# A change to a kernel

A Trainium2 kernel in raw Bass. Each change is traced through the code before it is run; then its result is given, and at the end why.

## The inputs

From the reference program:

~~~python
kernel_name = 'mk_decoder_postln_d2_seqx_r8_5637a0'
~~~

The reference program's inputs, by name, type and shape:

~~~text
x: float32 [32, 64, 128]
ctx_1024: float32 [32, 64, 128]
mask_BxS2_bf1: bool [32, 64]
L0_attn_Wq: float32 [128, 128]
L0_attn_bq: float32 [128]
L0_attn_Wk: float32 [128, 128]
L0_attn_bk: float32 [128]
L0_attn_Wv: float32 [128, 128]
L0_attn_bv: float32 [128]
L0_xattn_Wq: float32 [128, 128]
L0_xattn_bq: float32 [128]
L0_xattn_Wk: float32 [128, 128]
L0_xattn_bk: float32 [128]
L0_xattn_Wv: float32 [128, 128]
L0_xattn_bv: float32 [128]
L0_xattn_Wo: float32 [128, 128]
L0_xattn_bo: float32 [128]
L0_ffn_Wq: float32 [128, 128]
L0_ffn_bq: float32 [128]
L0_ffn_Wk: float32 [128, 128]
L0_ffn_bk: float32 [128]
L0_ffn_Wv: float32 [128, 128]
L0_ffn_bv: float32 [128]
L0_ffn_Wo: float32 [128, 128]
L0_ffn_bo: float32 [128]
L0_ffn_Wg: float32 [128, 8]
L0_ffn_bg: float32 [8]
L0_ffn_W1: float32 [8, 128, 512]
L0_ffn_b1: float32 [8, 512]
L0_ffn_W2: float32 [8, 512, 128]
L0_ffn_b2: float32 [8, 128]
L1_attn_w_qkv: float32 [128, 384]
L1_attn_b_qkv: float32 [384]
L1_attn_w_out: float32 [128, 128]
L1_attn_b_out: float32 [128]
L1_xattn_Wq: float32 [128, 128]
L1_xattn_bq: float32 [128]
L1_xattn_Wk: float32 [128, 128]
L1_xattn_bk: float32 [128]
L1_xattn_Wv: float32 [128, 128]
L1_xattn_bv: float32 [128]
L1_xattn_Wo: float32 [128, 128]
L1_xattn_bo: float32 [128]
L1_xattn_g0: float32 [128]
L1_xattn_b0: float32 [128]
L1_xattn_g1: float32 [128]
L1_xattn_b1: float32 [128]
L1_ffn_router_w: float32 [8, 128]
L1_ffn_w_gate: float32 [8, 256, 128]
L1_ffn_w_up: float32 [8, 256, 128]
L1_ffn_w_down: float32 [8, 128, 256]
~~~

## The kernel

This version passes the check below. Parts that the changes do not touch are left out, as marked.

~~~python
from contextlib import ExitStack
import concourse.bass as bass
from concourse import mybir
F32 = mybir.dt.float32
F16 = mybir.dt.float16
BF16 = mybir.dt.bfloat16
U8 = mybir.dt.uint8
ALU = mybir.AluOpType
ACT = mybir.ActivationFunctionType
AX = mybir.AxisListType.X
P = 128
D = 128
SEQ = 64
BATCH = 32
TOKENS = BATCH * SEQ
CHUNK = 512
TILES = CHUNK // P
SEQS = CHUNK // SEQ
SLOTS = 2
# ... lines 20 to 23 left out
GROUPS = 4
# ... lines 25 to 39 left out
W_MHA = {(m, w): 7 + 4 * m + n for m in range(3) for n, w in enumerate("qkvo")}
# ... lines 41 to 55 left out
C_MHA = {(m, w): 4 + 2 * m + n for m in range(3) for n, w in enumerate("qk")}
C_B1 = 10
C_PART = C_B1 + E * D0
NC = C_PART + 2
# ... lines 60 to 69 left out
def schedule():
# ... lines 71 to 74 left out
    def single(a):
        for s in range(SLOTS):
            for w in "qkv":
                yield ("bank", (w, a, s))
            yield ("split", ("v", a, s))
            yield ("split", ("q", a, s))
            yield ("split", ("k", a, s))
        for s in range(SLOTS):
            yield ("bank", ("s", a, s))
        for s in range(SLOTS):
            yield ("split", ("p", a, s))
            yield ("bank", ("pt", a, s))
        for s in range(SLOTS):
            yield ("bank", ("o", a, s))
            if a:
                yield ("split", ("o", a, s))
# ... lines 91 to 100 stand in the diff
        for i in range(VRING):
            yield ("bank", ("mv", m, i))
        for i in range(n + 3):
            if i < n:
                yield ("bank", ("n", m, i, 0))
                yield ("bank", ("n", m, i, 1))
            if 1 <= i <= n:
                yield ("bank", ("mt", m, i - 1))
            if 2 <= i < n + 2:
                for b in range(2):
                    yield ("bank", ("t", m, i - 2, b))
# ... lines 112 to 127 left out
    def ffn(f):
        for s in range(SLOTS):
            yield ("bank", ("g", f, s))
        if f == 0:
            for s in range(SLOTS):
                yield ("bank", ("gt", s))
                yield ("bank", ("gb", s))
        inner = (D0, F1)[f]
        n = SLOTS * E * inner
        for i in range(n + FLAG):
            if i < n:
                yield ("bank", ("up", f, i))
                if f == 1:
                    yield ("bank", ("ga", f, i))
                yield ("ring", ("h", f, i))
# ... lines 143 to 148 stand in the diff
    yield from mha(0)
    yield from tr("x2")
    yield from single(1)
    yield from tr("x3")
    yield from ffn(0)
    yield from tr("x4")
    yield from mha(1)
    yield from tr("x5")
    yield from mha(2)
    yield from tr("x6")
    yield from ffn(1)
FLAG = 3
class Signal:
    def __init__(self, sem, steps, inc=1, base=0):
        self.sem, self.steps, self.inc, self.base = sem, list(steps), inc, base
        self.at = {x: n for n, x in enumerate(self.steps)}
    def after(self, it, step):
        return it * (len(self.steps) * self.inc) + (self.base + (self.at[step] + 1) * self.inc)
    def before(self, it, step):
        return it * (len(self.steps) * self.inc) + (self.base + self.at[step] * self.inc)
def build(nc, t):
# ... lines 170 to 180 left out
    ctx = ExitStack()
    with ctx:
        def sb(name, shape, dt):
            return ctx.enter_context(nc.sbuf_tensor(name, shape, dt))
        def sem(name):
            return ctx.enter_context(nc.semaphore(name))
# ... lines 187 to 189 left out
        cb = sb("cb", [P, NC], F32)
# ... lines 191 to 199 left out
        xs = sb("xs", [P, SLOTS, TILES, D], F32)
        ys = sb("ys", [P, SLOTS, TILES, D], F32)
        os_ = ys[:].rearrange("p s t d -> p s (t d)")
        zs = sb("zs", [P, SLOTS, TILES, D], F32)
        qs = zs[:].rearrange("p s t d -> p s (t d)")
        xt = sb("xt", [P, SLOTS, 2, CHUNK], F16)
        ct = sb("ct", [P, SLOTS, 2, CHUNK], F16)
        qh = sb("qh", [P, SLOTS, 2, CHUNK], F16)
        kh = sb("kh", [P, SLOTS, 2, CHUNK], F16)
        oh = kh
        qstack = sb("qstack", [P, SLOTS, GROUPS, CHUNK], F16)
        kstack = sb("kstack", [P, SLOTS, 2, GROUPS * SEQS, 2, SEQ], F16)
# ... lines 212 to 218 left out
        amask = sb("amask", [P, SLOTS, CHUNK], BF16)
        kmask8 = sb("kmask8", [P, SLOTS, CHUNK], U8)
# ... lines 221 to 225 left out
        gates = sb("gates", [P, SLOTS, TILES, E], F32)
        gw = sb("gw", [P, SLOTS, 12, TILES, E], F32)
        gm = sb("gm", [P, SLOTS, 8, TILES], F32)
        gstack = qstack[:, :, 0].rearrange("p s (t c) -> p s t c", t=TILES)
# ... lines 230 to 236 stand in the diff
        pieces = [(o, min(SW, NW - o)) for o in range(0, NW, SW)]
        consts_in = sem("consts_in")
        stage_in = [sem(f"stage_in{i}") for i in range(2)]
        rot_done, w_hi, w_lo = sem("rot_done"), sem("w_hi"), sem("w_lo")
        small_prep, pool_prep = sem("small_prep"), sem("pool_prep")
        dve_link = sem("dve_link")
        pool_cleared = sem("pool_cleared")
# ... lines 244 to 250 stand in the diff
        acc_full = [Signal(sem(f"acc_full{b}"), accs[b::2]) for b in range(2)]
        acc_read = [Signal(sem(f"acc_read{b}"), accs[b::2], base=1) for b in range(2)]
        hi = Signal(sem("split_hi"), splits)
        from_sbuf = [x for x in splits if x[0] in ("p", "mo") or x[:2] in (("q", 0), ("k", 0), ("mk", 0))]
        lo = Signal(sem("split_lo"), from_sbuf)
        hidden = [r for r in rings if r[0] == "h"]
        r_hi = Signal(sem("ring_hi"), hidden)
        r_lo = Signal(sem("ring_lo"), rings)
# ... lines 259 to 270 stand in the diff
        v_hi = Signal(sem("v_hi"), [(m, i) for m in range(3) for i in range(n_tiles)])
        den_ln = Signal(sem("den_ln"), halves3)
        den_done = Signal(sem("den_reciprocal"), halves3)
        variance = Signal(sem("variance"), pairs(lns))
        rstd_done = Signal(sem("rstd"), pairs(lns))
        normed = Signal(sem("normalised"), pairs(lns[:2] + ["x1"] + lns[2:]))
        masks_ready = Signal(sem("masks_ready"), range(SLOTS))
        gate_in = Signal(sem("gate_shifted"), pairs(range(2)))
        gate_exp = Signal(sem("gate_exp"), pairs(range(2)))
        gate_stack = Signal(sem("gate_stack"), range(SLOTS))
        block = ctx.enter_context(nc.Block())
# ... lines 282 to 285 left out
        def full_sem(name):
            return full_of(name).sem
        def full_value(it, name):
            return full_of(name).after(it, name)
        def read_sem(name):
            return read_of(name).sem
        def read_value(it, name):
            return read_of(name).after(it, name)
# ... lines 294 to 297 left out
        def split_sem(name):
            return lo.sem if name in lo.at else read_sem(name)
        def split_value(it, name):
            return lo.after(it, name) if name in lo.at else read_value(it, name)
        def used_sem(ri):
            r = rings[ri]
            return full_sem(ends[r]) if r in ends else r_used.sem
# ... lines 305 to 310 left out
        def bank_of(name):
            return bank[bank_at[name] % BANKS] if name in bank_at else acc[acc_at[name] % 2]
# ... lines 313 to 325 left out
        single_dst = {"v": qstack, "q": qh, "k": kh, "p": kh, "o": oh}
        @block.sync
        def _(sp):
            zf = zs[:].rearrange("p s t d -> p (s t d)")
            yf = ys[:].rearrange("p s t d -> p (s t d)")
            sp.dma_start(kc[:], t["consts"]).then_inc(consts_in, 16)
            sp.dma_start(cb[:], t["col_bias"]).then_inc(consts_in, 16)
            sp.dma_start(r32[:].rearrange("p r c -> p (r c)")[:, 0:NS], t["consts16"]).then_inc(consts_in, 16)
            sp.dma_start(yf[:, 0:1024], t["row_bias"][:, 0:1024]).then_inc(consts_in, 16)
            sp.dma_start(zf[:, 0:NR - 1024], t["row_bias"][:, 1024:NR]).then_inc(consts_in, 16)
            for n, (o, c) in enumerate(pieces):
# ... lines 337 to 369 stand in the diff
            mm = nc.tensor.matmul
            def prod3(out, left, right, first=True, last=True, check=False):
                mm(out, left(0), right(0), start=first, stop=False, skip_group_check=check)
                mm(out, left(0), right(1), start=False, stop=False, skip_group_check=check)
# ... lines 374 to 378 left out
            def transposed(it, name, src, eye=K_ID):
                pe.wait_ge(free_sem(name), free_value(it, name))
                o = bank_of(name)
                for i in range(TILES):
                    last = nc.tensor.transpose(o[:, i * P:(i + 1) * P], src[:, i, :], kc[:, eye:eye + P])
                last.then_inc(full_sem(name), 1)
            def token_major(it, name, src, s, col, bias, n=D):
# ... lines 386 to 392 left out
                last.then_inc(full_sem(name), 1)
            def feature_major(it, name, col, src, s):
                pe.wait_ge(free_sem(name), free_value(it, name))
                prod3(bank_of(name)[:], weight(col), lambda k: src[:, s, k]).then_inc(full_sem(name), 1)
            def single(it, a, tname):
                for s in range(SLOTS):
                    pe.wait_ge(split_sem(("T", tname, s)), split_value(it, ("T", tname, s)))
# ... lines 400 to 402 left out
                for s in range(SLOTS):
                    pe.wait_ge(split_sem(("k", a, s)), split_value(it, ("k", a, s)))
# ... lines 405 to 408 left out
                    last.then_inc(full_sem(("s", a, s)), 1)
                for s in range(SLOTS):
                    pe.wait_ge(split_sem(("p", a, s)), split_value(it, ("p", a, s)))
# ... lines 412 to 417 left out
                    last.then_inc(full_sem(("pt", a, s)), 1)
                for s in range(SLOTS):
                    pe.wait_ge(read_sem(("pt", a, s)), read_value(it, ("pt", a, s)))
                    pe.wait_ge(free_sem(("o", a, s)), free_value(it, ("o", a, s)))
                    o = bank_of(("o", a, s))
                    for i in range(TILES):
                        v, pt = cols(qstack, s, i * P, P), cols(qh, s, i * P, P)
                        last = prod3(o[:, i * P:(i + 1) * P], *((v, pt) if a else (pt, v)))
                    last.then_inc(full_sem(("o", a, s)), 1)
                if a:
                    for s in range(SLOTS):
                        pe.wait_ge(split_sem(("o", a, s)), split_value(it, ("o", a, s)))
                        token_major(it, ("wo", a, s), oh, s, W_ONE[a, "o"] * D, R_ONE[a, "o"] * D)
            def mha(it, m, tname):
# ... lines 432 to 444 stand in the diff
                        a0 = (i % TILES) * P + b * SEQ
                        for p in range(2):
                            out = o[64 * p:64 * p + 64, b * 64:(b + 1) * 64]
                            prod3(out, cols(src, s, a0, SEQ), weight(W_MHA[m, "v"] * D + 64 * p, 64), last=False)
                            c = R_MHA[m, "v"] * D + 64 * p
                            last = mm(out, ones_rows[:, 0:SEQ], rb[:, c:c + 64], start=False, stop=True)
                    last.then_inc(full_sem(("mv", m, i)), 1)
                def scores(i):
                    s = i // TILES
                    if i % TILES == 0:
                        pe.wait_ge(k_in[s].sem, k_in[s].after(it, m))
                        pe.wait_ge(q_in[s].sem, q_in[s].after(it, m))
                        if m == 0:
                            pe.wait_ge(masks_ready.sem, masks_ready.after(it, s))
                    for hb in range(2):
                        pe.wait_ge(free_sem(("n", m, i, hb)), free_value(it, ("n", m, i, hb)))
                        o = bank_of(("n", m, i, hb))
                        for gi in range(2):
                            for b in range(2):
                                c0 = (i % TILES) * P + b * SEQ
                                g = 2 * hb + gi
                                keys = kstack[:, s, :, g * SEQS + c0 // SEQ].rearrange("p v u k -> p v (u k)")
# ... lines 467 to 470 left out
                        last.then_inc(full_sem(("n", m, i, hb)), 1)
                def maxima_t(i):
# ... lines 473 to 475 left out
                    nc.tensor.transpose(o[:, 0:P], mhl[:, i % 2, :], identb[:]).then_inc(full_sem(("mt", m, i)), 1)
                def scores_t(i):
                    s = i // TILES
                    pe.wait_ge(read_sem(("mt", m, i)), read_value(it, ("mt", m, i)))
                    for b in range(2):
# ... lines 481 to 488 left out
                        last.then_inc(full_sem(("t", m, i, b)), 1)
                def attend(i):
# ... lines 491 to 494 left out
                    pe.wait_ge(read_sem(("mv", m, i)), read_value(it, ("mv", m, i)))
# ... lines 496 to 510 left out
                    if i % 2 == 1:
                        last.then_inc(full_sem(name), 1)
# ... lines 513 to 527 left out
                if m == 2:
                    for s in range(SLOTS):
                        pe.wait_ge(f32_ready.sem, f32_ready.after(it, ("mo", m, s)))
                        transposed(it, ("ot", s), tiled(os_[:, s]), K_PERM)
                    for s in range(SLOTS):
                        pe.wait_ge(normed.sem, normed.after(it, ("la", s)))
                        transposed(it, ("T", "o", s), zs[:, s])
                for s in range(SLOTS):
                    pe.wait_ge(split_sem(("T", "o", s) if m == 2 else ("mo", m, s)), split_value(it, ("T", "o", s) if m == 2 else ("mo", m, s)))
                    token_major(it, ("mw", m, s), xt if m == 2 else oh, s, W_MHA[m, "o"] * D, R_MHA[m, "o"] * D)
            def ffn(it, f, tname):
                for s in range(SLOTS):
                    pe.wait_ge(split_sem(("T", tname, s)), split_value(it, ("T", tname, s)))
                    token_major(it, ("g", f, s), xt, s, W_G1 if f else W_G0, None if f else R_G0, E)
                if f == 0:
                    for s in range(SLOTS):
# ... lines 544 to 548 left out
                        last.then_inc(full_sem(("gt", s)), 1)
                        pe.wait_ge(read_sem(("gt", s)), read_value(it, ("gt", s)))
# ... lines 551 to 554 left out
                        last.then_inc(full_sem(("gb", s)), 1)
# ... lines 556 to 558 left out
                for i in range(n + FLAG):
# ... lines 560 to 564 left out
                    if i >= FLAG:
# ... lines 566 to 576 left out
                        if q % inner == inner - 1:
                            last.then_inc(full_sem(name), 1)
                        else:
                            last.then_inc(r_used.sem, 1)
            pe.wait_ge(small_prep, 1)
            pe.wait_ge(pool_prep, 1)
# ... lines 583 to 591 stand in the diff
                    for s in range(SLOTS):
                        pe.wait_ge(normed.sem, normed.after(it, (after, s)))
                        transposed(it, ("T", name, s), src[:, s])
                input_t("x1", xs, "l0")
                mha(it, 0, "x1")
                input_t("x2", xs, "l1")
                single(it, 1, "x2")
                input_t("x3", zs, "x1")
                ffn(it, 0, "x3")
                input_t("x4", xs, "l2")
                mha(it, 1, "x4")
                input_t("x5", xs, "l3")
# ... lines 604 to 607 left out
        def _(act):
            go = nc.scalar.activation
            def split_hi(it, name, dst, bias=None, f32=None):
                if f32 is None:
                    act.wait_ge(full_sem(name), full_value(it, name))
                    f32 = bank_of(name)[:]
                if bias is None:
                    go(dst, f32, ACT.Copy).then_inc(hi.sem, 1)
                else:
                    go(dst, f32, ACT.Identity, bias=cb[:, bias:bias + 1]).then_inc(hi.sem, 1)
            def transposed_hi(it, name, dst):
                for s in range(SLOTS):
                    split_hi(it, ("T", name, s), dst[:, s, 0])
            def single(it, a):
                for s in range(SLOTS):
                    split_hi(it, ("v", a, s), qstack[:, s, 0])
# ... lines 624 to 629 stand in the diff
                for s in range(SLOTS):
                    act.wait_ge(smax.sem, smax.after(it, (a, s)))
                    for i in range(TILES):
                        tile = os_[:, s, i * P:(i + 1) * P]
                        last = go(tile, tile, ACT.Exp, bias=sm[:, s, 1, i:i + 1], scale=ONE_SCALE[a], accum_out=sm[:, s, 2, i:i + 1])
                    last.then_inc(sexp.sem, 1)
                for s in range(SLOTS):
                    act.wait_ge(f32_ready.sem, f32_ready.after(it, ("p", a, s)))
                    split_hi(it, ("p", a, s), kh[:, s, 0], f32=os_[:, s])
                for s in range(SLOTS):
                    name = ("pt", a, s)
                    act.wait_ge(full_sem(name), full_value(it, name))
                    go(qh[:, s].rearrange("p k t -> p (k t)"), bank_of(name)[:].bitcast(F16), ACT.Copy).then_inc(read_sem(name), 1)
                if a:
                    for s in range(SLOTS):
# ... lines 645 to 654 stand in the diff
                        c = C_MHA[m, "q"]
                        go(qs[:, s], bank_of(("mq", m, s))[:], ACT.Identity, bias=cb[:, c:c + 1])
                    split_hi(it, ("mq", m, s), qh[:, s, 0], bias=C_MHA[m, "q"])
                def place_v(i):
                    name = ("mv", m, i)
                    act.wait_ge(full_sem(name), full_value(it, name))
# ... lines 661 to 667 left out
                for i in range(n_tiles + 3):
                    if 1 <= i <= n_tiles:
                        q = i - 1
                        name = ("mt", m, q)
                        act.wait_ge(full_sem(name), full_value(it, name))
                        if q >= 2:
                            act.wait_ge(full_sem(("t", m, q - 2, 1)), full_value(it, ("t", m, q - 2, 1)))
                        go(mt[:, q % 2, :], bank_of(name)[:].bitcast(BF16)[:, 0:P], ACT.Copy).then_inc(read_sem(name), 1)
                    if 2 <= i < n_tiles + 2:
                        for b in range(2):
                            name = ("t", m, i - 2, b)
                            ri = ring_at[name]
                            act.wait_ge(full_sem(name), full_value(it, name))
# ... lines 681 to 684 left out
                            bias = {"bias": mk_bias[:, s, sq:sq + 1]} if m == 0 else {}
                            go(r32[:, ri % RING, :], bank_of(name)[:], ACT.Exp, scale=MHA_SCALE, **bias)
                            go(rhl[:, ri % RING, 0, :], bank_of(name)[:], ACT.Exp, scale=MHA_SCALE, **bias).then_inc(read_sem(name), 1)
                    if i >= 3 and i - 3 + VRING < n_tiles:
                        place_v(i - 3 + VRING)
                    if i >= 3 and (i - 3) % 2 == 1:
                        h = (i - 3) // 2
                        name = ("pv", m, h)
                        act.wait_ge(full_sem(name), full_value(it, name))
# ... lines 694 to 698 left out
                if m < 2:
                    for s in range(SLOTS):
                        act.wait_ge(f32_ready.sem, f32_ready.after(it, ("mo", m, s)))
                        split_hi(it, ("mo", m, s), oh[:, s, 0], f32=os_[:, s])
                else:
                    for s in range(SLOTS):
                        act.wait_ge(full_sem(("ot", s)), full_value(it, ("ot", s)))
                        go(flat(ys, s), bank_of(("ot", s))[:], ACT.Copy).then_inc(read_sem(("ot", s)), 1)
                    transposed_hi(it, "o", xt)
                    for s in range(SLOTS):
                        name = ("mw", m, s)
                        act.wait_ge(full_sem(name), full_value(it, name))
                        go(flat(ys, s), bank_of(name)[:], ACT.Gelu).then_inc(read_sem(name), 1)
                    nc.scalar.preload_act_table_set(EXP_LN)
            def ffn(it, f):
# ... lines 714 to 719 left out
                if f == 0:
                    for s in range(SLOTS):
                        name = ("gt", s)
                        act.wait_ge(full_sem(name), full_value(it, name))
                        go(gtr[:, s], bank_of(name)[:].bitcast(F16)[:, 0:CHUNK], ACT.Copy).then_inc(read_sem(name), 1)
                n = SLOTS * E * (D0, F1)[f]
                for i in range(n + 1):
                    if i < n:
                        ri = ring_at["h", f, i]
                        name = ("ga" if f else "up", f, i)
                        act.wait_ge(full_sem(name), full_value(it, name))
                        act.wait_ge(r_lo.sem, r_lo.after(it, rings[ri - RING]))
                        if f == 0:
                            c = C_B1 + i % (E * D0)
                            go(r32[:, ri % RING, :], bank_of(name)[:], ACT.Relu, bias=cb[:, c:c + 1]).then_inc(read_sem(name), 1)
                        else:
                            go(r32[:, ri % RING, :], bank_of(name)[:], ACT.Silu).then_inc(read_sem(name), 1)
                    if f == 1 and i >= 1:
                        ri = ring_at["h", f, i - 1]
                        act.wait_ge(read_sem(("up", f, i - 1)), read_value(it, ("up", f, i - 1)))
# ... lines 740 to 742 left out
                act.wait_ge(stage_in[n % 2], 16 * (n // 2 + 1))
                if n == 0:
                    act.wait_ge(rot_done, 1)
                go(w[:, 0, o:o + c], stage[n % 2][:, 0:c], ACT.Copy).then_inc(w_hi, 1)
# ... lines 747 to 752 stand in the diff
                mha(it, 0)
                transposed_hi(it, "x2", xt)
                single(it, 1)
                transposed_hi(it, "x3", xt)
                ffn(it, 0)
                transposed_hi(it, "x4", xt)
                mha(it, 1)
                transposed_hi(it, "x5", xt)
# ... lines 761 to 766 stand in the diff
            def split_lo(it, name, dst, bias=None, f32=None):
                dve.wait_ge(hi.sem, hi.after(it, name))
                if f32 is not None:
                    v.tensor_tensor(dst[:, 1], f32, dst[:, 0], ALU.subtract).then_inc(lo.sem, 1)
                elif bias is None:
                    v.tensor_tensor(dst[:, 1], bank_of(name)[:], dst[:, 0], ALU.subtract).then_inc(read_sem(name), 1)
                else:
                    v.scalar_tensor_tensor(dst[:, 1], bank_of(name)[:], cb[:, bias:bias + 1], dst[:, 0], ALU.add, ALU.subtract).then_inc(read_sem(name), 1)
            def transposed_lo(it, name, dst):
                for s in range(SLOTS):
                    split_lo(it, ("T", name, s), dst[:, s])
            def norm_stats(it, name, s, src):
# ... lines 779 to 782 left out
                dve.sem_inc(aggr_turn, 1)
# ... lines 784 to 787 left out
                v.tensor_scalar(ve[:, s, :], mv[:, s, :, 1], EPS, None, ALU.add).then_inc(variance.sem, 1)
            def norm_apply(it, name, s, src, dst, affine=None):
# ... lines 790 to 792 left out
                if affine is not None:
# ... lines 794 to 796 left out
                    v.tensor_tensor(dst[:, s], dst[:, s], repeat(kc[:, c:c + D], TILES), ALU.mult).then_inc(dve_link, 1)
                    dve.wait_ge(dve_link, link_value(it))
                    last = v.tensor_tensor(dst[:, s], dst[:, s], repeat(kc[:, c + D:c + 2 * D], TILES), ALU.add)
                last.then_inc(normed.sem, 1)
            def residual_norm(it, name, step, res):
                for s in range(SLOTS):
                    dve.wait_ge(full_sem((*step, s)), full_value(it, (*step, s)))
                    sem_ = read_sem((*step, s))
                    v.tensor_tensor(flat(ys, s), bank_of((*step, s))[:], flat(res, s), ALU.add).then_inc(sem_, 1)
                    dve.wait_ge(read_sem((*step, s)), read_value(it, (*step, s)))
# ... lines 807 to 809 left out
            def single(it, a):
                for s in range(SLOTS):
                    if a == 0:
                        for x, dst in (("q", qs), ("k", os_)):
                            dve.wait_ge(full_sem((x, 0, s)), full_value(it, (x, 0, s)))
                            c = C_ONE[0, x]
                            v.scalar_tensor_tensor(tiled(dst[:, s], SEQS), tiled(bank_of((x, 0, s))[:], SEQS), cb[:, c:c + 1],
                                                   repeat(kc[:, K_ROPE:K_ROPE + SEQ], SEQS), ALU.add, ALU.mult).then_inc(read_sem((x, 0, s)), 1)
                            dve.wait_ge(read_sem((x, 0, s)), read_value(it, (x, 0, s)))
                            dve.sem_inc(f32_ready.sem, 1)
# ... lines 820 to 825 left out
                for s in range(SLOTS):
                    name = ("s", a, s)
                    dve.wait_ge(full_sem(name), full_value(it, name))
                    if a == 0:
                        dve.wait_ge(split_sem(("k", a, s)), split_value(it, ("k", a, s)))
                    v.tensor_tensor(tiled(os_[:, s]), tiled(bank_of(name)[:]), repeat(kc[:, K_CROSS:K_CROSS + P], TILES), ALU.add).then_inc(read_sem(name), 1)
                    dve.wait_ge(read_sem(name), read_value(it, name))
                    v.reduce_max(sm[:, s, 0, :], tiled(os_[:, s]), AX).then_inc(dve_link, 1)
                    dve.wait_ge(dve_link, link_value(it))
                    v.tensor_scalar(sm[:, s, 1, :], sm[:, s, 0, :], -ONE_SCALE[a], None, ALU.mult).then_inc(smax.sem, 1)
                for s in range(SLOTS):
# ... lines 837 to 839 left out
                    v.tensor_tensor(tiled(os_[:, s]), tiled(os_[:, s]), spread(sm[:, s, 3, :], P), ALU.mult).then_inc(f32_ready.sem, 1)
# ... lines 841 to 844 left out
                else:
                    for s in range(SLOTS):
                        split_lo(it, ("o", a, s), oh[:, s])
                    for s in range(SLOTS):
                        name = ("wo", a, s)
                        dve.wait_ge(full_sem(name), full_value(it, name))
                        v.tensor_tensor(flat(zs, s), bank_of(name)[:], flat(xs, s), ALU.add).then_inc(read_sem(name), 1)
                        dve.wait_ge(read_sem(name), read_value(it, name))
                        dve.sem_inc(normed.sem, 1)
            def masks(it):
                for s in range(SLOTS):
                    dve.wait_ge(chunk_in[s].sem, chunk_in[s].after(it, "in"))
                    v.tensor_copy(os_[:, s], kmask8[:, s]).then_inc(dve_link, 1)
                    dve.wait_ge(dve_link, link_value(it))
                    v.reduce_max(seq_any[:, s], tiled(os_[:, s], SEQS), AX).then_inc(dve_link, 1)
                    dve.wait_ge(dve_link, link_value(it))
                    v.tensor_tensor(tiled(os_[:, s], SEQS), tiled(os_[:, s], SEQS), spread(seq_any[:, s], SEQ), ALU.subtract).then_inc(dve_link, 1)
                    dve.wait_ge(dve_link, link_value(it))
                    v.tensor_scalar(amask[:, s], os_[:, s], -MASKED / MHA_SCALE, None, ALU.mult)
# ... lines 864 to 880 stand in the diff
                    name = ("mv", m, i)
                    dve.wait_ge(v_hi.sem, v_hi.after(it, (m, i)))
                    for p in range(2):
                        last = v.tensor_tensor(v_dst(i, 1, p), v_src(name, p), v_dst(i, 0, p), ALU.subtract)
                    last.then_inc(read_sem(name), 1)
                def maxima(i):
                    s, ti = i // TILES, i % TILES
                    for hb in range(2):
                        name = ("n", m, i, hb)
                        dve.wait_ge(full_sem(name), full_value(it, name))
                        v.reduce_max(mx[:, s, ti, 8 * hb:8 * hb + 8], tiled(bank_of(name)[:], 8), AX).then_inc(read_sem(name), 1)
                    dve.wait_ge(read_sem(("n", m, i, 1)), read_value(it, ("n", m, i, 1)))
                    if i >= 2:
                        dve.wait_ge(full_sem(("mt", m, i - 2)), full_value(it, ("mt", m, i - 2)))
# ... lines 895 to 899 left out
                for i in range(n_tiles + 3):
# ... lines 901 to 904 left out
                    if i >= 3 and (i - 3) % 2 == 1:
# ... lines 906 to 910 left out
                        v.tensor_tensor(os_[64:128, s, c:c + 256], o[64:128, 256:512], rden[64:128, h % 2, :], ALU.mult).then_inc(read_sem(name), 1)
                        if h % 2 == 1:
                            dve.wait_ge(read_sem(name), read_value(it, name))
                            if m == 2:
                                v.tensor_tensor(os_[:, s], os_[:, s], qs[:, s], ALU.add).then_inc(f32_ready.sem, 1)
                            else:
                                dve.sem_inc(f32_ready.sem, 1)
# ... lines 918 to 922 left out
                for s in range(SLOTS):
                    dve.wait_ge(read_sem(("ot", s)), read_value(it, ("ot", s)))
                    norm_stats(it, "la", s, ys)
                for s in range(SLOTS):
                    norm_apply(it, "la", s, ys, zs, 0)
                transposed_lo(it, "o", xt)
                for s in range(SLOTS):
                    dve.wait_ge(read_sem(("mw", m, s)), read_value(it, ("mw", m, s)))
                    v.tensor_tensor(flat(ys, s), flat(ys, s), flat(zs, s), ALU.add).then_inc(dve_link, 1)
                    dve.wait_ge(dve_link, link_value(it))
                    norm_stats(it, "lb", s, ys)
                for s in range(SLOTS):
                    norm_apply(it, "lb", s, ys, zs, 2)
# ... lines 936 to 941 stand in the diff
            def gates_dense(it, s):
                name = ("g", 0, s)
                dve.wait_ge(full_sem(name), full_value(it, name))
                lg = bank_of(name)[:, 0:TILES * E].rearrange("p (t e) -> p t e", e=E)
# ... lines 946 to 948 left out
                dve.wait_ge(read_sem(name), read_value(it, name))
                dve.sem_inc(gate_in.sem, 1)
# ... lines 951 to 955 left out
                v.tensor_tensor(gates[:, s], gw[:, s, 1], spread(gm[:, s, 2], E), ALU.mult).then_inc(dve_link, 1)
# ... lines 957 to 963 left out
            def gates_top2(it, s):
                name = ("g", 1, s)
                dve.wait_ge(full_sem(name), full_value(it, name))
# ... lines 967 to 970 left out
                def first_of(vals, top, c, onehot):
                    tt(onehot, vals, spread(top, E), ALU.is_equal).then_inc(dve_link, 1)
                    dve.wait_ge(dve_link, link_value(it))
                    stt(tmp, onehot, -float(E), iota, ALU.mult, ALU.add).then_inc(dve_link, 1)
# ... lines 975 to 979 left out
                def within(top, t_, keep):
                    tt(tmp, ab, spread(top, E), ALU.max).then_inc(dve_link, 1)
                    dve.wait_ge(dve_link, link_value(it))
                    stt(keep, tmp, 0.02, t_, ALU.mult, ALU.is_ge).then_inc(dve_link, 1)
                    dve.wait_ge(dve_link, link_value(it))
                v.tensor_copy(lg, bank_of(name)[:, 0:TILES * E].rearrange("p (t e) -> p t e", e=E)).then_inc(read_sem(name), 1)
                dve.wait_ge(read_sem(name), read_value(it, name))
                v.reduce_max(m1, lg, AX).then_inc(dve_link, 1)
                dve.wait_ge(dve_link, link_value(it))
                stt(ab, lg, -1.0, lg, ALU.mult, ALU.max).then_inc(dve_link, 1)
# ... lines 990 to 994 left out
                stt(masked, one1, -1e30, lg, ALU.mult, ALU.add).then_inc(dve_link, 1)
# ... lines 996 to 1002 left out
                dve.sem_inc(gate_in.sem, 1)
                dve.wait_ge(gate_exp.sem, gate_exp.after(it, (1, s)))
                tt(k1, k1, e1, ALU.mult).then_inc(dve_link, 1)
                dve.wait_ge(dve_link, link_value(it))
                tt(k2, k2, e2, ALU.mult).then_inc(dve_link, 1)
# ... lines 1008 to 1022 left out
            def ffn(it, f):
# ... lines 1024 to 1035 left out
                for i in range(n + FLAG):
                    if i < n:
                        ri = ring_at["h", f, i]
                        f32, slot = r32[:, ri % RING, :], ri % RING
                        if f == 0:
                            dve.wait_ge(read_sem(("up", f, i)), read_value(it, ("up", f, i)))
                            dve.wait_ge(used_sem(ri - RING), used_value(it, ri - RING))
                            v.tensor_copy(rhl[:, slot, 0, :], f32).then_inc(r_hi.sem, 1)
                        else:
                            dve.wait_ge(read_sem(("ga", f, i)), read_value(it, ("ga", f, i)))
                            dve.wait_ge(full_sem(("up", f, i)), full_value(it, ("up", f, i)))
                            v.tensor_tensor(f32, bank_of(("up", f, i))[:], f32, ALU.mult).then_inc(read_sem(("up", f, i)), 1)
                    if i >= FLAG and (i - FLAG) % inner == inner - 1:
# ... lines 1049 to 1051 left out
                        dve.wait_ge(full_sem(name), full_value(it, name))
                        src = xs if f and e == 0 else ys
# ... lines 1054 to 1057 left out
                        dve.wait_ge(read_sem(name), read_value(it, name))
# ... lines 1059 to 1062 left out
            for sig in read + acc_read:
                dve.sem_inc(sig.sem, 1)
# ... lines 1065 to 1068 left out
            def after(ins):
                prep_count[0] += 1
                ins.then_inc(first_links, 1)
                dve.wait_ge(first_links, prep_count[0])
# ... lines 1073 to 1092 left out
            after(v.tensor_tensor(tmp[:, 1], wq[:, 1], wq[:, 0], ALU.add))
            v.tensor_copy(stage[0][:, 0:2 * D], yf[:, 0:2 * D]).then_inc(rot_done, 1)
            dve.wait_ge(rot_done, 1)
            dve.sem_inc(small_prep, 1)
            for n, (o, c) in enumerate(pieces):
                dve.wait_ge(w_hi, n + 1)
                v.tensor_tensor(w[:, 1, o:o + c], stage[n % 2][:, 0:c], w[:, 0, o:o + c], ALU.subtract).then_inc(w_lo, 1)
            with dve.Fori(0, ITERS) as it:
# ... lines 1101 to 1106 stand in the diff
                mha(it, 0)
                transposed_lo(it, "x2", xt)
                single(it, 1)
                transposed_lo(it, "x3", xt)
                ffn(it, 0)
                transposed_lo(it, "x4", xt)
                mha(it, 1)
                transposed_lo(it, "x5", xt)
                mha(it, 2)
                transposed_lo(it, "x6", xt)
# ... lines 1117 to 1119 left out
        def _(pool):
# ... lines 1121 to 1125 left out
            def part_lo(it, r):
                ri = ring_at[r] % RING
                if r[0] == "t":
                    pool.wait_ge(read_sem(r), read_value(it, r))
# ... lines 1130 to 1153 left out
            g.memset(kstack[:].rearrange("p s v g u t -> p (s v g u t)"), 0.0).then_inc(pool_prep, 1)
# ... lines 1155 to 1247 left out
~~~

## The check

Each version is built for the chip and then run in the instruction-level simulator with its race detector on. The run must end, and the outputs must be finite and agree with the reference within bounds. A version can fail by a data race, a semaphore race, a deadlock, NaN or inf, wrong values, a read of memory that it has not written, or a refusal by the build. The simulator fills memory that was never written with NaN and refuses most reads of bytes that still belong to an earlier tile.

## Change 1, to the kernel above

~~~diff
--- before.py
+++ after.py
@@ -91,10 +91,13 @@
         if a:
             for s in range(SLOTS):
                 yield ("bank", ("wo", a, s))
+    def keys(m, s):
+        yield ("bank", ("mk", m, s))
+        yield ("split", ("mk", m, s))
     def mha(m):
         for s in range(SLOTS):
-            yield ("bank", ("mk", m, s))
-            yield ("split", ("mk", m, s))
+            if m == 1:
+                yield from keys(m, s)
             yield ("bank", ("mq", m, s))
             yield ("split", ("mq", m, s))
         n = SLOTS * TILES
@@ -143,6 +146,9 @@
             if i >= FLAG and (i - FLAG) % inner == 0:
                 yield ("acc", ("y", f, (i - FLAG) // inner))
     yield from tr("c")
+    for s in range(SLOTS):
+        for m in (0, 2):
+            yield from keys(m, s)
     yield from tr("x0")
     yield from single(0)
     yield from tr("x1")
@@ -230,7 +236,7 @@
         gtr = qh[:, :, 0]
         bank = [ctx.enter_context(nc.psum_tensor(f"bank{i}", [P, CHUNK], F32)) for i in range(BANKS)]
         acc = [ctx.enter_context(nc.psum_tensor(f"acc{i}", [P, CHUNK], F32)) for i in range(2)]
-        kd = [nc.dram_tensor(f"k_scratch{s}", [P, GROUPS, CHUNK], F16, kind="Internal").ap() for s in range(SLOTS)]
+        kd = [[nc.dram_tensor(f"k_scratch{m}{s}", [P, GROUPS, CHUNK], F16, kind="Internal").ap() for s in range(SLOTS)] for m in range(3)]
         qd = [nc.dram_tensor(f"q_scratch{s}", [P, GROUPS, CHUNK], F16, kind="Internal").ap() for s in range(SLOTS)]
         stage = [kstack[:, s].rearrange("p v g u t -> p (v g u t)").bitcast(F32) for s in range(SLOTS)]
         SW = GROUPS * 4 * CHUNK // 2
@@ -244,7 +250,7 @@
         aggr_turn = sem("aggr_turn")
         prep_link = sem("prep_link")
         pairs = lambda xs_: [(x, s) for x in xs_ for s in range(SLOTS)]
-        chunk_in = [Signal(sem(f"chunk_in{s}"), ["in"], 64) for s in range(SLOTS)]
+        chunk_in = [Signal(sem(f"chunk_in{s}"), ["in"], 48) for s in range(SLOTS)]
         stored = Signal(sem("stored"), range(SLOTS), 16, base=1)
         full = [Signal(sem(f"bank_full{b}"), banks[b::BANKS]) for b in range(BANKS)]
         read = [Signal(sem(f"bank_read{b}"), banks[b::BANKS], base=1) for b in range(BANKS)]
@@ -259,12 +265,16 @@
         ends = {r: (("pv", r[1], r[2] // 2) if r[0] == "t" else ("y", r[1], r[2] // (D0, F1)[r[1]])) for r in rings
                 if (r[0] == "t" and r[2] % 2 and r[3]) or (r[0] == "h" and (r[2] + 1) % (D0, F1)[r[1]] == 0)}
         r_used = Signal(sem("ring_used"), [r for r in rings if r not in ends])
-        f32_ready = Signal(sem("f32_ready"), [(w_, 0, s) for s in range(SLOTS) for w_ in "qk"]
-                           + [(k, m, s) for k, m in (("p", 0), ("mk", 0), ("mo", 0), ("p", 1), ("mo", 1), ("mo", 2)) for s in range(SLOTS)])
+        f32_ready = Signal(sem("f32_ready"), [("mk", 0, s) for s in range(SLOTS)] + [(w_, 0, s) for s in range(SLOTS) for w_ in "qk"]
+                           + [(k, m, s) for k, m in (("p", 0), ("mo", 0), ("p", 1), ("mo", 1), ("mo", 2)) for s in range(SLOTS)])
         smax = Signal(sem("softmax_max"), pairs(range(2)))
         sexp = Signal(sem("softmax_exp"), pairs(range(2)))
-        kq_stored = {x: [Signal(sem(f"{x}_stored{s}"), range(3), 64) for s in range(SLOTS)] for x in "kq"}
+        k_stored = [[Signal(sem(f"k_stored{m}{s}"), range(1), 64) for s in range(SLOTS)] for m in range(3)]
+        q_stored = [Signal(sem(f"q_stored{s}"), range(3), 64) for s in range(SLOTS)]
         k_in = [Signal(sem(f"k_stacked{s}"), range(3), 64) for s in range(SLOTS)]
+        k_back = Signal(sem("k_back"), range(SLOTS), 32)
+        zs_free = Signal(sem("context_used"), range(SLOTS), base=1)
+        ctx_in = [Signal(sem(f"ctx_in{s}"), ["in"], 16) for s in range(SLOTS)]
         q_in = [Signal(sem(f"q_stacked{s}"), range(3), 16) for s in range(SLOTS)]
         halves3 = [(m, h) for m in range(3) for h in range(n_tiles // 2)]
         max_split = Signal(sem("max_split"), [(m, i) for m in range(3) for i in range(n_tiles)])
@@ -337,33 +347,66 @@
                 if n >= 2:
                     sp.wait_ge(w_lo, n - 1)
                 sp.dma_start(stage[n % 2][:, 0:c], t["weights"][:, o:o + c]).then_inc(stage_in[n % 2], 16)
+            sp.sem_inc(zs_free.sem, 1)
             sp.sem_inc(stored.sem, 1)
             sp.wait_ge(small_prep, 1)
             with sp.Fori(0, ITERS) as it:
+                sp.wait_ge(zs_free.sem, zs_free.before(it, 0))
+                for s in range(SLOTS):
+                    base = it * (SLOTS * CHUNK) + s * CHUNK
+                    sp.dma_start(zs[:, s], t["ctx"][bass.ds(base, CHUNK), :].rearrange("(t p) d -> p t d", p=P)).then_inc(ctx_in[s].sem, 16)
                 sp.wait_ge(stored.sem, stored.before(it, 0))
                 for s in range(SLOTS):
                     base = it * (SLOTS * CHUNK) + s * CHUNK
-                    sp.dma_start(xs[:, s], t["x"][bass.ds(base, CHUNK), :].rearrange("(t p) d -> p t d", p=P)).then_inc(chunk_in[s].sem, 16)
-                    sp.dma_start(zs[:, s], t["ctx"][bass.ds(base, CHUNK), :].rearrange("(t p) d -> p t d", p=P)).then_inc(chunk_in[s].sem, 16)
                     sp.dma_start(kmask8[:, s], t["mask_row"][:, bass.ds(base, CHUNK)].broadcast_to([P, CHUNK])).then_inc(chunk_in[s].sem, 16)
                     sp.dma_start(mk8[:, s], t["mask_cols"][:, bass.ds(it * (SLOTS * SEQS) + s * SEQS, SEQS)]).then_inc(chunk_in[s].sem, 16)
+                    sp.dma_start(xs[:, s], t["x"][bass.ds(base, CHUNK), :].rearrange("(t p) d -> p t d", p=P)).then_inc(chunk_in[s].sem, 16)
+                def by_parts(scratch):
+                    return scratch.rearrange("(ui a b) g t -> a b ui g t", a=2, b=2)
+                def store_k(m, src, s):
+                    for a in range(2):
+                        for b in range(2):
+                            sp.dma_start(by_parts(kd[m][s])[a, b], src[:, s, a]).then_inc(k_stored[m][s].sem, 16)
+                def store_q(s):
+                    for b in range(2):
+                        for a in range(2):
+                            sp.dma_start(by_parts(qd[s])[a, b], qh[:, s, b]).then_inc(q_stored[s].sem, 16)
+                def stack_k(m, s):
+                    for u in range(4):
+                        sp.dma_start(kstack[32 * u:32 * u + 32, s, u // 2, :, u % 2, :],
+                                     kd[m][s][32 * u:32 * u + 32].rearrange("r g (s k) -> r (g s) k", k=SEQ)).then_inc(k_in[s].sem, 16)
+                def stack_q(s):
+                    sp.dma_start(qstack[:, s], qd[s]).then_inc(q_in[s].sem, 16)
+                for s in range(SLOTS):
+                    for m, src in ((0, kh), (2, qh)):
+                        sp.wait_ge(split_sem(("mk", m, s)), split_value(it, ("mk", m, s)))
+                        store_k(m, src, s)
+                for s in range(SLOTS):
+                    sp.wait_ge(k_stored[0][s].sem, k_stored[0][s].after(it, 0))
+                    stack_k(0, s)
                 for m in range(3):
-                    for s in range(SLOTS):
-                        for x, src, dst in (("k", kh, kd), ("q", qh, qd)):
-                            sp.wait_ge(split_sem(("m" + x, m, s)), split_value(it, ("m" + x, m, s)))
-                            view = dst[s].rearrange("(ui a b) g t -> a b ui g t", a=2, b=2)
+                    if m == 2:
+                        for s in range(SLOTS):
+                            name = ("t", 1, TILES * (s + 1) - 1, 1)
+                            sp.wait_ge(full_sem(name), full_value(it, name))
+                            sp.wait_ge(k_stored[2][s].sem, k_stored[2][s].after(it, 0))
+                            stack_k(2, s)
+                        for s in range(SLOTS):
+                            sp.wait_ge(full_sem(("mw", 1, s)), full_value(it, ("mw", 1, s)))
                             for a in range(2):
-                                for b in range(2):
-                                    sp.dma_start(view[a, b], src[:, s, a if x == "k" else b]).then_inc(kq_stored[x][s].sem, 16)
-                        sp.wait_ge(kq_stored["k"][s].sem, kq_stored["k"][s].after(it, m))
-                        for u in range(4):
-                            sp.dma_start(kstack[32 * u:32 * u + 32, s, u // 2, :, u % 2, :], kd[s][32 * u:32 * u + 32].rearrange("r g (s k) -> r (g s) k", k=SEQ)).then_inc(k_in[s].sem, 16)
-                        sp.wait_ge(kq_stored["q"][s].sem, kq_stored["q"][s].after(it, m))
-                        sp.dma_start(qstack[:, s], qd[s]).then_inc(q_in[s].sem, 16)
-                for s in range(SLOTS):
-                    base = it * (SLOTS * CHUNK) + s * CHUNK
-                    sp.wait_ge(normed.sem, normed.after(it, ("l5", s)))
-                    sp.dma_start(t["out"][bass.ds(base, CHUNK), :].rearrange("(t p) d -> p t d", p=P), xs[:, s]).then_inc(stored.sem, 16)
+                                sp.dma_start(kh[:, s, a], by_parts(kd[2][s])[a, 0]).then_inc(k_back.sem, 16)
+                    for s in range(SLOTS):
+                        if m == 1:
+                            sp.wait_ge(split_sem(("mk", m, s)), split_value(it, ("mk", m, s)))
+                            store_k(m, kh, s)
+                        sp.wait_ge(split_sem(("mq", m, s)), split_value(it, ("mq", m, s)))
+                        store_q(s)
+                    for s in range(SLOTS):
+                        if m == 1:
+                            sp.wait_ge(k_stored[1][s].sem, k_stored[1][s].after(it, 0))
+                            stack_k(1, s)
+                        sp.wait_ge(q_stored[s].sem, q_stored[s].after(it, m))
+                        stack_q(s)
             sp.wait_ge(stored.sem, stored.before(ITERS, 0))
         @block.tensor
         def _(pe):
@@ -432,13 +475,14 @@
                 src_kv = xt if m == 1 else ct
                 for s in range(SLOTS):
                     pe.wait_ge(split_sem(("T", tname, s)), split_value(it, ("T", tname, s)))
-                    feature_major(it, ("mk", m, s), W_MHA[m, "k"] * D, src_kv, s)
+                    if m == 1:
+                        feature_major(it, ("mk", m, s), W_MHA[m, "k"] * D, xt, s)
                     feature_major(it, ("mq", m, s), W_MHA[m, "q"] * D, xt, s)
                 def values_of(i):
                     s = i // TILES
                     src = kh if m == 2 else src_kv
                     if m == 2:
-                        pe.wait_ge(split_sem(("mk", m, s)), split_value(it, ("mk", m, s)))
+                        pe.wait_ge(k_back.sem, k_back.after(it, s))
                     pe.wait_ge(free_sem(("mv", m, i)), free_value(it, ("mv", m, i)))
                     o = bank_of(("mv", m, i))
                     for b in range(2):
@@ -583,9 +627,14 @@
             pe.wait_ge(w_lo, len(pieces))
             with pe.Fori(0, ITERS) as it:
                 for s in range(SLOTS):
+                    pe.wait_ge(ctx_in[s].sem, ctx_in[s].after(it, "in"))
+                    transposed(it, ("T", "c", s), zs[:, s])
+                for s in range(SLOTS):
+                    pe.wait_ge(split_sem(("T", "c", s)), split_value(it, ("T", "c", s)))
+                    for m in (0, 2):
+                        feature_major(it, ("mk", m, s), W_MHA[m, "k"] * D, ct, s)
+                for s in range(SLOTS):
                     pe.wait_ge(chunk_in[s].sem, chunk_in[s].after(it, "in"))
-                    transposed(it, ("T", "c", s), zs[:, s])
-                for s in range(SLOTS):
                     transposed(it, ("T", "x0", s), xs[:, s])
                 single(it, 0, "x0")
                 def input_t(name, src, after):
@@ -624,6 +673,8 @@
                     for x, dst, f32 in (("q", qh, qs), ("k", kh, os_)):
                         if a == 0:
                             act.wait_ge(f32_ready.sem, f32_ready.after(it, (x, 0, s)))
+                            stacked = k_stored[2 if x == "q" else 0][s]
+                            act.wait_ge(stacked.sem, stacked.after(it, 0))
                             split_hi(it, (x, a, s), dst[:, s, 0], f32=f32[:, s])
                         else:
                             split_hi(it, (x, a, s), dst[:, s, 0], bias=C_ONE[a, x])
@@ -645,10 +696,7 @@
                         split_hi(it, ("o", a, s), oh[:, s, 0])
             def mha(it, m):
                 for s in range(SLOTS):
-                    if m == 0:
-                        act.wait_ge(f32_ready.sem, f32_ready.after(it, ("mk", 0, s)))
-                        split_hi(it, ("mk", m, s), kh[:, s, 0], f32=qs[:, s])
-                    else:
+                    if m == 1:
                         split_hi(it, ("mk", m, s), kh[:, s, 0], bias=C_MHA[m, "k"])
                     if m == 2:
                         act.wait_ge(full_sem(("mq", m, s)), full_value(it, ("mq", m, s)))
@@ -747,6 +795,10 @@
             with act.Fori(0, ITERS) as it:
                 nc.scalar.preload_act_table_set(EXP_LN)
                 transposed_hi(it, "c", ct)
+                for s in range(SLOTS):
+                    act.wait_ge(f32_ready.sem, f32_ready.after(it, ("mk", 0, s)))
+                    split_hi(it, ("mk", 0, s), kh[:, s, 0], f32=qs[:, s])
+                    split_hi(it, ("mk", 2, s), qh[:, s, 0], bias=C_MHA[2, "k"])
                 transposed_hi(it, "x0", xt)
                 single(it, 0)
                 transposed_hi(it, "x1", xt)
@@ -761,6 +813,10 @@
                 mha(it, 2)
                 transposed_hi(it, "x6", xt)
                 ffn(it, 1)
+                for s in range(SLOTS):
+                    base = it * (SLOTS * CHUNK) + s * CHUNK
+                    act.wait_ge(normed.sem, normed.after(it, ("l5", s)))
+                    act.dma_start(t["out"][bass.ds(base, CHUNK), :].rearrange("(t p) d -> p t d", p=P), xs[:, s]).then_inc(stored.sem, 16)
         @block.vector
         def _(dve):
             v = nc.vector
@@ -864,17 +920,19 @@
                     v.tensor_tensor(mk_bias[:, s], mk8[:, s], seq_any[:, s], ALU.subtract).then_inc(dve_link, 1)
                     dve.wait_ge(dve_link, link_value(it))
                     v.tensor_scalar(mk_bias[:, s], mk_bias[:, s], -MASKED, None, ALU.mult).then_inc(masks_ready.sem, 1)
+            def context_keys(it):
+                for s in range(SLOTS):
+                    name = ("mk", 0, s)
+                    dve.wait_ge(full_sem(name), full_value(it, name))
+                    c = C_MHA[0, "k"]
+                    v.scalar_tensor_tensor(qs[:, s], bank_of(name)[:], cb[:, c:c + 1], kmask8[:, s], ALU.add, ALU.mult).then_inc(read_sem(name), 1)
+                    dve.wait_ge(read_sem(name), read_value(it, name))
+                    dve.sem_inc(f32_ready.sem, 1)
+                    split_lo(it, name, kh[:, s], f32=qs[:, s])
+                    split_lo(it, ("mk", 2, s), qh[:, s], bias=C_MHA[2, "k"])
             def mha(it, m):
                 for s in range(SLOTS):
-                    if m == 0:
-                        name = ("mk", 0, s)
-                        dve.wait_ge(full_sem(name), full_value(it, name))
-                        c = C_MHA[0, "k"]
-                        v.scalar_tensor_tensor(qs[:, s], bank_of(name)[:], cb[:, c:c + 1], kmask8[:, s], ALU.add, ALU.mult).then_inc(read_sem(name), 1)
-                        dve.wait_ge(read_sem(name), read_value(it, name))
-                        dve.sem_inc(f32_ready.sem, 1)
-                        split_lo(it, name, kh[:, s], f32=qs[:, s])
-                    else:
+                    if m == 1:
                         split_lo(it, ("mk", m, s), kh[:, s], bias=C_MHA[m, "k"])
                     split_lo(it, ("mq", m, s), qh[:, s], bias=C_MHA[m, "q"])
                 def place_v(i):
@@ -936,6 +994,7 @@
                     dve.wait_ge(normed.sem, normed.after(it, ("lb", s)))
                     v.tensor_tensor(flat(ys, s), flat(zs, s), flat(xs, s), ALU.add).then_inc(dve_link, 1)
                     dve.wait_ge(dve_link, link_value(it))
+                    dve.sem_inc(zs_free.sem, 1)
                     norm_stats(it, "l4", s, ys)
                 for s in range(SLOTS):
                     norm_apply(it, "l4", s, ys, xs)
@@ -1101,6 +1160,7 @@
                 links[0] = 0
                 masks(it)
                 transposed_lo(it, "c", ct)
+                context_keys(it)
                 transposed_lo(it, "x0", xt)
                 single(it, 0)
                 transposed_lo(it, "x1", xt)
~~~

### Trace

1. Hunks in order.
 - Schedule: `keys(m, s)` yields the "mk" bank and split. `mha` keeps it for m=1; m=0 and m=2 move after `tr("c")`.
 - DRAM: `kd` becomes three by two scratches.
 - Semaphores: `chunk_in` goes from 64 to 48. `f32_ready` puts ("mk",0,s) first. `k_stored[m][s]`, `k_back` (one semaphore, two steps of 32), `zs_free` and `ctx_in[s]` are new; `q_stored[s]` is `kq_stored["q"][s]` under a new name.
 - SP: early ctx load into `zs`, early stores of keys 0 and 2, early `stack_k(0)`, later `stack_k(2)`, reload of `kh` from `kd[2]`. The output store leaves SP.
 - PE: context transposes and keys first. `values_of` at m=2 waits on `k_back`.
 - ACT: key splits early, two waits in `single(0)`, output DMA at the iteration's end.
 - DVE: `context_keys`, and a `zs_free` increment after the l4 sum.

2. Do the schedule lists match the engines? The schedule gives mk0 s0, mk2 s0, mk0 s1, mk2 s1. PE runs `for m in (0, 2)` inside s, which is the same order. ACT splits `("mk", 0, s)` then `("mk", 2, s)` inside s. DVE does `split_lo` in the same order. In `f32_ready`, DVE increments mk0 s0, mk0 s1, then q and k per slot in `single(0)`, and then p, as listed. The lists agree.

3. `chunk_in`: three DMAs (kmask8, mk8, xs) per slot give 48, and each slot has its own semaphore. `masks` and the x0 transposes wait for the total. `ctx_in[s]` has one DMA of 16. These counts are exact.

4. `zs` prefetch. `zs_free.before(it, 0)` is 2·it + 1: value 1 at it=0, met by `sp.sem_inc(zs_free.sem, 1)`, and 3 at it=1. DVE increments per slot after `v.tensor_tensor(flat(ys, s), flat(zs, s), flat(xs, s), ALU.add)` and its link wait, so the read has completed. Does ffn(1) touch `zs` afterwards? The printed part uses `src = xs if f and e == 0 else ys`; lines 1054 to 1057 and 1059 to 1062 are left out. In the next iteration `context_keys` overwrites `qs`, which is `zs`, after `full_sem(("mk", 0, s))`. PE issues that matmul after both context transposes, and matmuls complete in order. ACT's read of `qs` for the mk0 high half is ordered by `hi` before `split_lo`, and hence before the q write in `single(0)`.

5. `kh` and `qh` while SP stores them. SP reads `kh` for m=0 and `qh` for m=2, 4 DMAs of 16 per semaphore, total 64. Before rewriting, ACT takes `stacked = k_stored[2 if x == "q" else 0][s]` and waits for `stacked.after(it, 0)`, which is 64 at it=0 and 128 at it=1. DVE's low-half writes follow `hi`. No partial count is waited for, so the reuse is ordered.

6. `kstack`. `stack_k(0, s)` in a later iteration comes after splits that ACT makes only after waiting for l5, well past the last scores of mha(2). At m=2, SP waits for `("t", 1, TILES * (s + 1) - 1, 1)`: tile 3 for slot 0, tile 7 for slot 1. The scores of a tile come before its transposed scores on PE, so every mha(1) read of that slot is over. `k_in[s]` counts 64 per m per slot, and PE met its m=1 wait before those scores. That holds too.

7. Output store. `stored.before(it, 0)` is 32·it + 1: 33 at it=1, which is the sum of both slots' DMAs and the initial 1. Only the total is waited for, so the completion order of the two output DMAs does not matter. The issuing engine waits for l5 per slot. DMA from ACT is legal HWDGE.

8. The reload. SP runs, for s=0 then s=1:
 `sp.wait_ge(full_sem(("mw", 1, s)), ...)` and, for a in 0 and 1, `sp.dma_start(kh[:, s, a], by_parts(kd[2][s])[a, 0]).then_inc(k_back.sem, 16)`.
 Data: `store_k` wrote `src[:, s, a]` to `[a, b]`, so `[a, 0]` returns half a in the same partition order. The mw wait shows PE's reads of `oh`, which is `kh`, are finished. The content is right.

9. Is the `k_back` count right for slot 0? `k_back = Signal(sem("k_back"), range(SLOTS), 32)` is one semaphore for four DMAs. PE waits `k_back.after(it, s)`: at it=0 this is 32 for slot 0 (tiles 0 to 3) and 64 for slot 1. Does anything stop the slot 1 DMAs from starting before slot 0's have landed? Between them SP waits only for ("mw",1,1). PE issues that group right after ("mw",1,0), with no `k_back` wait before it. SP does not wait for `k_back` itself. So all four can be in flight together.

10. What can meet the value 32? Each DMA posts its 16 from engines that finish independently. The Trainium skill's DMA page says that completion is not FIFO per issuing engine and that two in-flight DMAs sharing one semaphore can let a wait pass before the earlier has landed. Example: slot 0 has posted 20 of its 32 and slot 1 has posted 12; the sum is 32, and PE starts `values_of(0)` reading `kh[:, 0, k]` with parts of the reload missing. PE reaches this wait only after x5 and the query projections, but no wait on PE's path shows slot 0's landing.

11. Does another wait close it? Before `values_of`, PE waits on splits of T x5 and on bank frees; none depends on the reload. `q_in` is waited in `scores` and comes from other DMAs. Later iterations repeat it: at it=1 the slot 0 value is 96, while 128 is the total. The slot 1 wait is for the total and is sound.

12. Weighing. Steps 2 to 8 found no missing order in the printed lines and no deadlock. The remaining fault is the intermediate wait on `k_back`: 32 can be reached by slot 0's increments or by a mixture with slot 1's. The associated unordered access is PE's read of `kh` against the reload, but the cause and the first thing met is the wait on the semaphore. Numbers would often be right in a timed run, so the detector is what should report it. The forecast is a semaphore race at PE's slot 0 wait on `k_back`, in the first iteration's mha(2).

Verdict before the run: it fails with a semaphore race (chance of passing: 14 in 100).

### Result

The version failed with a semaphore race.

~~~text
SemaphoreRace: PE (I-4354) waits for semaphore $149 k_back >= 32, which can be met by SP (I-230) (incremented it to 16), SP (I-231) (incremented it to 32) and also by SP (I-233) (incremented it to 48), SP (I-234) (incremented it to 64): on hardware the wait may pass after either.
~~~

## Trying a fix

Steps 9 to 11 found this: PE's `k_back >= 32` is slot 0's value in the first iteration, SP (I-230) and (I-231) are its DMAs, and (I-233) and (I-234) are slot 1's. Each slot needs its own semaphore, so that every wait is for a total.

~~~diff
--- before.py
+++ after.py
@@ -273,5 +273,5 @@
         q_stored = [Signal(sem(f"q_stored{s}"), range(3), 64) for s in range(SLOTS)]
         k_in = [Signal(sem(f"k_stacked{s}"), range(3), 64) for s in range(SLOTS)]
-        k_back = Signal(sem("k_back"), range(SLOTS), 32)
+        k_back = [Signal(sem(f"k_back{s}"), range(1), 32) for s in range(SLOTS)]
         zs_free = Signal(sem("context_used"), range(SLOTS), base=1)
         ctx_in = [Signal(sem(f"ctx_in{s}"), ["in"], 16) for s in range(SLOTS)]
@@ -395,5 +395,5 @@
                             sp.wait_ge(full_sem(("mw", 1, s)), full_value(it, ("mw", 1, s)))
                             for a in range(2):
-                                sp.dma_start(kh[:, s, a], by_parts(kd[2][s])[a, 0]).then_inc(k_back.sem, 16)
+                                sp.dma_start(kh[:, s, a], by_parts(kd[2][s])[a, 0]).then_inc(k_back[s].sem, 16)
                     for s in range(SLOTS):
                         if m == 1:
@@ -483,5 +483,5 @@
                     src = kh if m == 2 else src_kv
                     if m == 2:
-                        pe.wait_ge(k_back.sem, k_back.after(it, s))
+                        pe.wait_ge(k_back[s].sem, k_back[s].after(it, 0))
                     pe.wait_ge(free_sem(("mv", m, i)), free_value(it, ("mv", m, i)))
                     o = bank_of(("mv", m, i))
~~~

Each slot now has two DMAs of 16 per iteration and PE waits for 32·(it + 1), the whole of them. The next iteration's reload depends on PE having passed this wait, so nothing can be counted early. One more semaphore is used; the message shows number 149 of 256, which likely leaves room. The remaining risk is a second fault that the first hid, most likely the early `zs` load against left-out lines of ffn(1). A pass is expected. Chance of passing: 85 in 100.

The patched version passed the check.

The run confirms the cause and the three patched lines together; no line was tested alone, and the patched version was not run on a chip. The patch cures the fault and keeps the overlap of the two slots' reloads, at the price of one more semaphore. SP could instead wait between the slots for slot 0's full count, which would give up that overlap. The early `zs` load, which the forecast doubted on left-out lines, raised no failure.

## Why change 1 failed

The deciding rule is on the Trainium skill's DMA page: a DMA's increments come from engines that finish independently, so a count below the total does not show which DMA has landed. The page asks for one semaphore per in-flight slot.

Before the change these lines had no reload: the keys of m=2 were split into `kh` within `mha`, and PE waited for `split_sem(("mk", m, s))`. On a chip (not run) PE could read `kh` with part of slot 0's reload missing, giving wrong values; the page reports stale reads of this kind on trn2.

The trace in hindsight. The forecast of the trace was right, by the right cause. Steps 9 and 10 decided it, and both hold. The recounts hold: 48 for `chunk_in`, 33 for `stored`, 96 against a total of 128 for `k_back` in the second iteration. Steps 4 and 11 partly rest on left-out lines: the rest of `ffn` for `zs`, and `free_sem` for the bank frees. The patched version keeps the rest of the change, so its pass shows that the left-out lines hold no fault that the checker reports; it does not settle what a chip would do.

To carry over. When a change gives DMAs for several slots one semaphore, check every wait below the total. It is safe if each DMA that it does not count is issued in an order after that wait, or after the full increments of the DMAs that it counts. Otherwise wait for the total, or give each in-flight slot its own semaphore.
